# Re-budgeting of the small SBUF buffers and the Q ring, with a new order for the QKV block products and the fill rate

A Trainium2 kernel in Tile, reviewed for correctness before it was run.

## The reference

~~~python
import numpy as np
import jax
import jax.numpy as jnp
def _softmax(x, axis=-1):
    return jax.nn.softmax(x, axis=axis)
def _gelu(x):
    return jax.nn.gelu(x, approximate=True)
def _silu(x):
    return jax.nn.silu(x)
def _sigmoid(x):
    return jax.nn.sigmoid(x)
def _layernorm(x, axis=-1, eps=1e-05):
    m = jnp.mean(x, axis=axis, keepdims=True)
    v = jnp.var(x, axis=axis, keepdims=True)
    return (x - m) / jnp.sqrt(v + eps)
def _scatter_add(tgt, idx, src, axis=0):
    return tgt.at[idx].add(src)
def _segment_sum(src, seg, n):
    return jax.ops.segment_sum(src, seg, n)
kernel_name = 'mk_decoder_preln_d1_seqx_r4_af1ab0'
def setup_inputs(seed: int=0):
    np.random.seed(seed)
    _w = jnp.asarray
    def _rec_inputs():
        import jax
        import jax.numpy as jnp
        _rk = jax.random.key(seed)
        x = -0.000125 + 0.9999 * jax.random.normal(jax.random.fold_in(_rk, 1), (2, 512, 1024), jnp.float32)
        _lenS = 512 - jax.random.randint(jax.random.fold_in(_rk, 7), (2,), 0, max(1, 512 // 4) + 1, jnp.int32)
        _lenS2 = 1024 - jax.random.randint(jax.random.fold_in(_rk, 8), (2,), 0, max(1, 1024 // 4) + 1, jnp.int32)
        _ctx_4096P = jax.random.normal(jax.random.fold_in(_rk, 11), (2, 16, 1024), jnp.float32)
        _ctx_4096c = jax.random.dirichlet(jax.random.fold_in(_rk, 511), 0.3 * jnp.ones((16,), jnp.float32), (2, 1024))
        _ctx_4096t = jnp.einsum('bsk,bkd->bsd', _ctx_4096c, _ctx_4096P)
        _ctx_4096t = _ctx_4096t * jax.lax.rsqrt(jnp.mean(jnp.square(_ctx_4096t)) + 1e-12) * 0.953939
        ctx_4096 = -5.72187e-05 + 0.999849 * (_ctx_4096t + 0.3 * jax.random.normal(jax.random.fold_in(_rk, 611), (2, 1024, 1024), jnp.float32))
        return (x, ctx_4096)
    x, ctx_4096 = _rec_inputs()
    def _L0_attn_setup():
        import jax, jax.numpy as jnp
        import numpy as np
        import math
        D_MODEL = 1024
        NUM_HEADS = 32
        NUM_KV_HEADS = 8
        HEAD_DIM = D_MODEL // NUM_HEADS
        GROUP = NUM_HEADS // NUM_KV_HEADS
        SEQ_LEN = 512
        BATCH = 2
        ROPE_THETA = 10000.0
        def apply_rope(x, start_pos=0):
            b, h, s, hd = x.shape
            inv_freq = 1.0 / ROPE_THETA ** (jnp.arange(0, hd, 2, dtype=jnp.float32) / hd)
            pos = jnp.arange(start_pos, start_pos + s, dtype=jnp.float32)
            ang = pos[:, None] * inv_freq[None, :]
            cos = jnp.cos(ang).astype(x.dtype)
            sin = jnp.sin(ang).astype(x.dtype)
            xr = x[..., 0::2]
            xi = x[..., 1::2]
            out_r = xr * cos - xi * sin
            out_i = xr * sin + xi * cos
            return jnp.stack([out_r, out_i], axis=-1).reshape(b, h, s, hd)
        key = jax.random.key(seed)
        ks = jax.random.split(key, 5)
        qkv_dim = HEAD_DIM * (NUM_HEADS + 2 * NUM_KV_HEADS)
        scale = 1.0 / math.sqrt(D_MODEL)
        return {'x': jax.random.normal(ks[0], (BATCH, SEQ_LEN, D_MODEL), jnp.float32), 'w_qkv': jax.random.normal(ks[1], (qkv_dim, D_MODEL), jnp.float32) * scale, 'b_qkv': jax.random.normal(ks[2], (qkv_dim,), jnp.float32) * 0.01, 'w_o': jax.random.normal(ks[3], (D_MODEL, D_MODEL), jnp.float32) * scale, 'b_o': jax.random.normal(ks[4], (D_MODEL,), jnp.float32) * 0.01}
    _L0_attn_all = _L0_attn_setup()
    _L0_attn_in = {k: v for k, v in _L0_attn_all.items() if k in ('w_qkv', 'b_qkv', 'w_o', 'b_o')}
    del _L0_attn_all
    def _L0_xattn_setup():
        import jax, jax.numpy as jnp
        import numpy as np
        QMIN = 0.0
        QMAX = 255.0
        def fake_quant(x, scale, zp):
            s = scale.reshape(())
            z = zp.reshape(())
            q = jnp.clip(jnp.round(x / s + z), QMIN, QMAX)
            return (q - z) * s
        key = jax.random.key(seed)
        k1, k2 = jax.random.split(key)
        B, M, K, N = (4, 512, 1024, 1024)
        x1 = jax.random.normal(k1, (B, M, K), dtype=jnp.float32)
        x2 = jax.random.normal(k2, (B, K, N), dtype=jnp.float32)
        x1_scale = jnp.full((1,), 8.0 / 255.0, dtype=jnp.float32)
        x1_zp = jnp.full((1,), 128.0, dtype=jnp.float32)
        x2_scale = jnp.full((1,), 8.0 / 255.0, dtype=jnp.float32)
        x2_zp = jnp.full((1,), 128.0, dtype=jnp.float32)
        return {'x1': x1, 'x2': x2, 'x1_scale': x1_scale, 'x1_zp': x1_zp, 'x2_scale': x2_scale, 'x2_zp': x2_zp}
    _L0_xattn_all = _L0_xattn_setup()
    _L0_xattn_in = {k: v for k, v in _L0_xattn_all.items() if k in ('x1_scale', 'x1_zp', 'x2_scale', 'x2_zp')}
    del _L0_xattn_all
    def _L0_ffn_setup():
        import jax, jax.numpy as jnp
        import numpy as np
        import math
        B, S, IN, OUT = (4, 512, 1024, 1024)
        E, R, K = (8, 64, 128)
        SCALE = 64.0 / 64.0
        MULTIPLIER = 1.0
        key = jax.random.key(seed)
        ks = jax.random.split(key, 6)
        return {'x': jax.random.normal(ks[0], (B, S, IN), jnp.float32), 'W_org': jax.random.normal(ks[1], (OUT, IN), jnp.float32) * 0.02, 'lora_down': jax.random.normal(ks[2], (E, IN, R), jnp.float32) * 0.02, 'lora_up': jax.random.normal(ks[3], (E, R, OUT), jnp.float32) * 0.02, 'lora_keys': jax.random.normal(ks[4], (E, K), jnp.float32), 'Wq': jax.random.normal(ks[5], (K, IN), jnp.float32) * 0.02}
    _L0_ffn_all = _L0_ffn_setup()
    _L0_ffn_in = {k: v for k, v in _L0_ffn_all.items() if k in ('W_org', 'lora_down', 'lora_up', 'lora_keys', 'Wq')}
    del _L0_ffn_all
    return {'x': x, 'ctx_4096': ctx_4096, 'L0_attn_w_qkv': _L0_attn_in['w_qkv'], 'L0_attn_b_qkv': _L0_attn_in['b_qkv'], 'L0_attn_w_o': _L0_attn_in['w_o'], 'L0_attn_b_o': _L0_attn_in['b_o'], 'L0_xattn_x1_scale': _L0_xattn_in['x1_scale'], 'L0_xattn_x1_zp': _L0_xattn_in['x1_zp'], 'L0_xattn_x2_scale': _L0_xattn_in['x2_scale'], 'L0_xattn_x2_zp': _L0_xattn_in['x2_zp'], 'L0_ffn_W_org': _L0_ffn_in['W_org'], 'L0_ffn_lora_down': _L0_ffn_in['lora_down'], 'L0_ffn_lora_up': _L0_ffn_in['lora_up'], 'L0_ffn_lora_keys': _L0_ffn_in['lora_keys'], 'L0_ffn_Wq': _L0_ffn_in['Wq']}
def reference(x, ctx_4096, L0_attn_w_qkv, L0_attn_b_qkv, L0_attn_w_o, L0_attn_b_o, L0_xattn_x1_scale, L0_xattn_x1_zp, L0_xattn_x2_scale, L0_xattn_x2_zp, L0_ffn_W_org, L0_ffn_lora_down, L0_ffn_lora_up, L0_ffn_lora_keys, L0_ffn_Wq):
    import jax
    import jax.numpy as jnp
    def _L0_attn_ref(x, w_qkv, b_qkv, w_o, b_o):
        import jax, jax.numpy as jnp
        import numpy as np
        import math
        D_MODEL = 1024
        NUM_HEADS = 32
        NUM_KV_HEADS = 8
        HEAD_DIM = D_MODEL // NUM_HEADS
        GROUP = NUM_HEADS // NUM_KV_HEADS
        SEQ_LEN = 512
        BATCH = 2
        ROPE_THETA = 10000.0
        def apply_rope(x, start_pos=0):
            b, h, s, hd = x.shape
            inv_freq = 1.0 / ROPE_THETA ** (jnp.arange(0, hd, 2, dtype=jnp.float32) / hd)
            pos = jnp.arange(start_pos, start_pos + s, dtype=jnp.float32)
            ang = pos[:, None] * inv_freq[None, :]
            cos = jnp.cos(ang).astype(x.dtype)
            sin = jnp.sin(ang).astype(x.dtype)
            xr = x[..., 0::2]
            xi = x[..., 1::2]
            out_r = xr * cos - xi * sin
            out_i = xr * sin + xi * cos
            return jnp.stack([out_r, out_i], axis=-1).reshape(b, h, s, hd)
        bs, seq_len, d_model = x.shape
        qkv = x @ w_qkv.T + b_qkv
        q_dim = NUM_HEADS * HEAD_DIM
        kv_dim = NUM_KV_HEADS * HEAD_DIM
        q, k, v = jnp.split(qkv, [q_dim, q_dim + kv_dim], axis=-1)
        q = q.reshape(bs, seq_len, NUM_HEADS, HEAD_DIM).transpose(0, 2, 1, 3)
        k = k.reshape(bs, seq_len, NUM_KV_HEADS, HEAD_DIM).transpose(0, 2, 1, 3)
        v = v.reshape(bs, seq_len, NUM_KV_HEADS, HEAD_DIM).transpose(0, 2, 1, 3)
        q = apply_rope(q, 0)
        k = apply_rope(k, 0)
        k = jnp.repeat(k, GROUP, axis=1)
        v = jnp.repeat(v, GROUP, axis=1)
        scores = jnp.einsum('bhqd,bhkd->bhqk', q, k) / math.sqrt(HEAD_DIM)
        causal = jnp.tril(jnp.ones((seq_len, seq_len), dtype=bool))
        scores = jnp.where(causal[None, None, :, :], scores, jnp.float32(-1e+20))
        attn = jax.nn.softmax(scores, axis=-1)
        out = jnp.einsum('bhqk,bhkd->bhqd', attn, v)
        out = out.transpose(0, 2, 1, 3).reshape(bs, seq_len, d_model)
        return out @ w_o.T + b_o
    def _L0_xattn_ref(x1, x2, x1_scale, x1_zp, x2_scale, x2_zp):
        import jax, jax.numpy as jnp
        import numpy as np
        QMIN = 0.0
        QMAX = 255.0
        def fake_quant(x, scale, zp):
            s = scale.reshape(())
            z = zp.reshape(())
            q = jnp.clip(jnp.round(x / s + z), QMIN, QMAX)
            return (q - z) * s
        q1 = fake_quant(x1, x1_scale, x1_zp)
        q2 = fake_quant(x2, x2_scale, x2_zp)
        return jnp.matmul(q1, q2)
    def _L0_ffn_ref(x, W_org, lora_down, lora_up, lora_keys, Wq):
        import jax, jax.numpy as jnp
        import numpy as np
        import math
        B, S, IN, OUT = (4, 512, 1024, 1024)
        E, R, K = (8, 64, 128)
        SCALE = 64.0 / 64.0
        MULTIPLIER = 1.0
        base = jnp.einsum('bsi,oi->bso', x, W_org)
        q = jnp.einsum('bi,ki->bk', x.mean(axis=1), Wq)
        scores = jnp.einsum('bk,ek->be', q, lora_keys) / math.sqrt(K)
        coeffs = jax.nn.softmax(scores, axis=-1)
        h = jnp.einsum('bsi,eir->bser', x, lora_down)
        delta = jnp.einsum('be,bser,ero->bso', coeffs, h, lora_up)
        return base + delta * (SCALE * MULTIPLIER)
    x = x + _L0_attn_ref(_layernorm(x, axis=-1), L0_attn_w_qkv, L0_attn_b_qkv, L0_attn_w_o, L0_attn_b_o)
    x = x + _L0_xattn_ref(_layernorm(x, axis=-1), ctx_4096, L0_xattn_x1_scale, L0_xattn_x1_zp, L0_xattn_x2_scale, L0_xattn_x2_zp)
    x = x + _L0_ffn_ref(_layernorm(x, axis=-1), L0_ffn_W_org, L0_ffn_lora_down, L0_ffn_lora_up, L0_ffn_lora_keys, L0_ffn_Wq)
    return x
_drawn_inputs = setup_inputs
def setup_inputs(seed=0):
    import zlib
    import numpy as np
    out = dict(_drawn_inputs(seed))
    spreads = {}
    factors = {'L0_attn_b_qkv': 3.943,
     'L0_attn_b_o': 4.196,
     'L0_ffn_lora_down': 8.0,
     'L0_ffn_lora_up': 8.0,
     'L0_ffn_lora_keys': 8.0,
     'L0_ffn_Wq': 8.0}
    for name, (base, spread) in spreads.items():
        noise = np.random.default_rng([zlib.crc32(name.encode()), seed]).standard_normal(out[name].shape)
        drawn = base * np.exp(spread * noise) if base else spread * noise
        out[name] = jnp.asarray(drawn.astype(out[name].dtype))
    for name, factor in factors.items():
        out[name] = (out[name] * factor).astype(out[name].dtype)
    return out
~~~

## The kernel before

This version passed the check below.

Parts that the change does not touch are left out, as marked.

~~~python
import math
from contextlib import ExitStack
import concourse.bass as bass
import concourse.tile as tile
from concourse import mybir
from concourse.masks import make_identity
from concourse._compat import with_exitstack
F32 = mybir.dt.float32
BF16 = mybir.dt.bfloat16
AF = mybir.ActivationFunctionType
ALU = mybir.AluOpType
AX = mybir.AxisListType
P = 128
B, S, D = 2, 512, 1024
NH, NKV, HD = 32, 8, 32
CTX = 1024
E, R = 8, 64
KD = 128
NT = S // P
NK = D // P
NC = NH * HD // P
KV = NKV * HD
EPS = 1e-5
QMIN, QMAX = 0.0, 255.0
ROUND = 1.5 * 2.0**23
MASKED = -1e20
BIG = 3.0e38
HALF = 128.0
EXP_AND_LOG = 6
QBUFS = 11
IN_ORDER = {
    getattr(mybir.EngineType, n) for n in ('PE', 'DVE', 'Activation', 'Pool')
}
NS = 3
QUERIES = ((3,), (2,), (1, 0))
KEYS = ((0,), (1,), (2, 3))
SLOT_S = (2.7, 0.0, 2.9)
SLOT_T = (1.4, 2.2, 1.8)
FILL_1 = 113
FILL_2 = 80.0
class Regions:
    def __init__(self):
        self.parts = []
    def latest(self, part, engine=None):
        p0, p1, f0, f1 = part
        return max(
            (
                e[4]
                for e in self.parts
                if e[0] < p1 and p0 < e[1] and e[2] < f1 and f0 < e[3] and e[5] != engine
            ),
            default=0.0,
        )
    def last(self):
        return max((e[4] for e in self.parts), default=0.0)
    def add(self, part, us, engine):
        p0, p1, f0, f1 = part
        self.parts = [
            e
            for e in self.parts
            if not (p0 <= e[0] and e[1] <= p1 and f0 <= e[2] and e[3] <= f1 and e[4] <= us)
        ]
        self.parts.append((p0, p1, f0, f1, us, engine))
def _free(ap):
    n = 1
    for _, size in ap.ap[1:]:
        n *= size
    return n
def _part(ap):
    step, rows = ap.ap[0]
    width = 1 + sum((size - 1) * stride for stride, size in ap.ap[1:])
    row, col = divmod(ap.offset, step) if step else (0, ap.offset)
    return row, row + rows, col, col + width
class Clocks:
    SMALL = 0.22
    FIXED = {"BNStats": 0.60, "BNStatsAggregate": 0.24, "StreamShuffle": 0.76, "Reciprocal": 0.25}
    def __init__(self, nc):
        self.nc = nc
        self.seen = 0
        self.at = {"PE": 0.0, "DVE": 0.0, "Activation": 0.0, "Pool": 0.0, "DMA": 0.0}
        self.written = {}
# ... lines 82 to 86 left out
    def tile(self, group, bufs, name):
        slots = self.slots.setdefault(group, [])
        self.catch_up()
        if len(slots) == bufs:
            old = min(slots, key=lambda n: self.used.get(n, 1 << 60))
            slots.remove(old)
            self.before[name] = old
        slots.append(name)
        self.written[name], self.read[name] = Regions(), Regions()
    def when(self, ap):
# ... lines 97 to 106 left out
    def add(self, ins):
# ... lines 108 to 169 left out
        for name, part in sources:
            self.read[name].add(part, done or end, engine)
        self.log(ins, engine, names, start)
    def log(self, *_):
        pass
@with_exitstack
# ... lines 176 to 195 left out
):
# ... lines 197 to 209 left out
    class Pool:
        def __init__(self, of, name, bufs):
            self.of, self.name, self.bufs = of, name, bufs
        def tile(self, shape, dtype, tag=None, bufs=None, name=None):
            more = {} if bufs is None else {"bufs": bufs}
            t = self.of.tile(shape, dtype, tag=tag, name=name, **more)
            clocks.tile((self.name, tag), bufs or self.bufs, t.name)
            return t
    def pool(name, bufs, on=stack, **kw):
        return Pool(on.enter_context(tc.tile_pool(name=name, bufs=bufs, **kw)), name, bufs)
    PSUM = bass.MemoryType.PSUM
# ... lines 221 to 224 left out
    xnp = pool("xn", 2)
    small = pool("small", 2)
    ps_mm = pool("ps_mm", 3, space=PSUM)
    attn = ExitStack()
    kvp = pool("kv", 2, attn)
    qtp = pool("qt", QBUFS, attn)
    rope = pool("rope", 1, attn)
    ptp = pool("pt", 1, attn)
# ... lines 233 to 236 left out
    def constant(shape, name, dtype=F32):
        return const.tile(shape, dtype, tag=name, name=name)
    def load_x(dst, i):
        nc.sync.dma_start(dst, x[i * P : (i + 1) * P, :])
    xt = [xres.tile([P, D], F32, tag=f"x{t}", name=f"x0_{t}") for t in range(NT)]
# ... lines 242 to 266 left out
    for i in range(2):
        m = constant([P, NT, 4, 32], f"terms{i}", BF16)
        nc.gpsimd.memset(m, 0.0)
        terms.append(m)
    def load_tiles(src, name, cols, per, width, where):
        rows = src.shape[0]
        tiles = []
        for j in range(rows // P // per):
# ... lines 275 to 277 left out
            )
            tiles.append(w)
        return lambda k: tiles[k // per][:, k % per, :]
    def load_rows(src, name, where):
        n = src.shape[1]
        return load_tiles(src, name, slice(0, n), 1024 // n, n, where)
    def ring_a(shape, name, dtype=F32):
        return ring.tile(shape, dtype, tag="a", bufs=4, name=name)
    def ring_b(shape, name, dtype=F32):
        return ring.tile(shape, dtype, tag="b", bufs=8, name=name)
# ... lines 288 to 290 left out
    def mm(shape, name, dtype=F32):
# ... lines 292 to 296 left out
        return mm_pools[mm_count[0] % len(mm_pools)].tile(shape, dtype, tag="mm", name=name)
# ... lines 298 to 302 left out
    def moments(src, name):
        st = small.tile([P, 2, 6], F32, tag="bnst", bufs=4, name=f"st_{name}")
        for h in range(2):
            nc.vector.bn_stats(st[:, h, :], src[:, h * 512 : (h + 1) * 512])
        mv = small.tile([P, 2], F32, tag="mv", bufs=4, name=f"mv_{name}")
        nc.vector.bn_aggr(mv, st.rearrange("p a b -> p (a b)"))
        rstd = small.tile([P, 1], F32, tag="rstd", bufs=4, name=f"rstd_{name}")
# ... lines 310 to 330 left out
    LEAD = 0.6
# ... lines 332 to 361 left out
    def force(key):
        while key not in done:
            name = next(n for n in sorted(lanes) if any(h.key == key for h in lanes[n]))
            hop = lanes[name][0]
            if hop.can and not hop.can():
                name = next(n for n in sorted(lanes) if not lanes[n][0].can or lanes[n][0].can())
            take(name)
    queue = []
    credit = [0.0]
    at = [0.0]
    last_resort = [iter(())]
    weighted = [0]
    attended = [0]
    def step():
        i = next((i for i, (key, _) in enumerate(queue) if may_start(key)), 0)
        queue.insert(0, queue.pop(i))
        key, gen = queue[0]
        begun.add(key)
        try:
            us = next(gen)
            if us is None:
                return False
            credit[0] -= us
            dispatch()
        except StopIteration:
            queue.pop(0)
            finish(key)
        return True
    begun = set()
    q_live = [0]
    def may_start(key):
        if key == "post":
            return attended[0] >= NC - 1
        if key in begun:
            return True
        if key[0] == "values" and not ready(("vT", 0, 1) if key[1] == 0 else ("vT", 1, 0)):
            return False
        return all(k in done for k in after(key)) and q_live[0] + new_tiles(key) <= QBUFS
    def after(key):
        if key[0] == "second":
            return [("first", 2)]
        if key[0] == "third":
            return [("second", c) for c in (("k", 0), (1, "v"), (2, 3))[key[1]]]
        if key[0] == "values":
            return [("third", 1) if key[1] else ("second", "v")]
        return []
    def new_tiles(key):
        if key[0] == "first":
            return 6
        return 0 if key[0] != "second" or key[1] == "k" else 1 if key[1] == "v" else 2
    def any_may():
        return any(may_start(key) for key, _ in queue)
    def fill(us):
        credit[0] += us
        while credit[0] > 0 and any_may():
            if not step():
                credit[0] = min(credit[0], 3.0)
                break
    def hold(us):
        while clocks.now("PE") + 0.45 < us:
            if not (any_may() and step()) and next(last_resort[0], None) is None:
                break
    def need(key):
        while key not in done:
            if any(hop.key == key for hops in lanes.values() for hop in hops):
                force(key)
            else:
                step()
    def minus_(out_, a_, b_):
        nc.vector.tensor_tensor(out_, a_, b_, ALU.subtract)
    free = [False]
    xn_free = [2]
    a1_free = [2]
    def take_xn():
        assert xn_free[0] > 0
        xn_free[0] -= 1
    def give_xn():
        xn_free[0] += 1
    swap = [i ^ 1 for i in range(32)]
    xT, kTs, vs, qTs, wo = {}, {}, {}, {}, []
    def rotate(dst, src, bias_col, key):
        name = "_".join(map(str, key))
        bias = bqk_sb[:, bias_col : bias_col + 1]
        bias_swapped = bsw_sb[:, bias_col : bias_col + 1]
        sh = []
        def first():
            sh.append(rope.tile([P, S], F32, tag="sh", name=f"sh_{name}"))
            nc.vector.stream_shuffle(sh[0], src, swap)
        def second():
            nc.vector.scalar_tensor_tensor(sh[0], sh[0], bias_swapped, sin_sb, ALU.add, ALU.mult)
        def third():
# ... lines 453 to 455 left out
        lane(
            (0, "rope"),
            Hop("DVE", first, lambda: [src]),
            Hop("DVE", second),
            Hop("DVE", third),
            Hop("DVE", fourth, key=key, made=lambda: [dst]),
        )
    LOW, HIGH = slice(0, NK // 2), slice(NK // 2, NK)
    WHOLE = slice(0, S)
    COLUMNS = ("k", 0, 1, "v", 2, 3)
    left, right = {}, {}
    vT = {}
    def new_q(name):
        assert q_live[0] < QBUFS
        q_live[0] += 1
        return qtp.tile([P, S], F32, tag="qT", name=name)
    def place(col, b, half):
        if col == "k":
            if b not in kTs:
                kTs[b] = kvp.tile([P, 2, S], F32, tag="kT", name=f"kT{b}")
            return kTs[b][:, half, :]
        if col == "v":
            if b not in vs:
                vs[b] = kvp.tile([P, NT, KV], F32, tag="v", name=f"v{b}")
# ... lines 480 to 494 left out
    def add(col, dst, ps, other, key, bias=None, in_mm=True):
# ... lines 496 to 502 left out
        if in_mm:
            unread.append(key)
        lane((0, "rope"), Hop("DVE", piece, lambda: [ps, other], key=key, made=lambda: [dst]))
    def quarter(ps, weight, xs_, part=WHOLE):
# ... lines 507 to 516 left out
    def g_kept(c, part=WHOLE, bank=None):
# ... lines 518 to 521 left out
        if bank is None:
            unread.append(key)
        lane(
            (0, "rope"),
            Hop("Activation", lambda: nc.scalar.copy(dst, src), lambda: [src], key=key),
        )
    def g_first(c, part=WHOLE, bank=None):
        ps = mm([P, S], f"pj_{c}_2") if bank is None else bank
        yield from quarter(ps, left[c][:, HIGH, :], xT[0][1], part)
# ... lines 531 to 536 left out
    def g_second(c):
# ... lines 538 to 543 left out
        add(c, both, ps, both, ("U2", c))
        if c == COLUMNS[-1]:
            force(("T", c, 4))
            give_xn()
# ... lines 548 to 557 left out
    def g_third(cols):
# ... lines 559 to 572 left out
        for c in cols:
            if isinstance(c, int):
                for _ in range(2):
                    k = len(wo)
                    wo_k = ring_b([P, D], f"wo{k}")
                    nc.sync.dma_start(wo_k, woT[k * P : (k + 1) * P, :])
                    wo.append(wo_k)
    def g_values(b, halves_):
        banks = []
        for half in halves_:
            force(("vT", b, half) if not (b and half) else ("U7", "v"))
            src = place("v", b, half)
            ps = mm([P, NT, P], f"tv{b}_{half}")
            for t in range(NT):
                nc.tensor.transpose(ps[:, t, :], src[:, t * P : (t + 1) * P], ident)
                yield 0.11
            banks.append(ps)
        for half, ps in zip(halves_, banks):
            evacuate(vs[b][:, :, half * P : (half + 1) * P], ps)
# ... lines 592 to 594 left out
    def weight_sums(c):
        i = COLUMNS.index(c)
        low, high = left[c][:, LOW, :], left[c][:, HIGH, :]
        other_low, other_high = right[c][:, LOW, :], right[c][:, HIGH, :]
        def second():
            if not t2s:
                take_xn()
                t2s.append(xnp.tile([P, 2, NK // 2, P], F32, tag="xn", name="t2"))
            t2[c] = t2s[0][:, i % 2, :, :]
            of_pool(t2[c], other_high, low)
        def fourth():
            of_pool(high, high, t2[c])
        may = lambda: xn_free[0] > 0 if i == 0 else i == 1 or ("P6", COLUMNS[i - 2]) in done
        lane(
            (3, "T"),
            Hop("Pool", lambda: of_pool(low, other_low, low), lambda: [low, other_low], key=("T", c, 1)),
            Hop("Pool", second, lambda: [other_high], may, ("T", c, 2), lambda: [t2[c]]),
            Hop("Pool", lambda: of_pool(other_low, other_high, other_low), key=("T", c, 3)),
            Hop("Pool", fourth, key=("T", c, 4)),
# ... lines 614 to 617 left out
    def sums_of_x():
        n = NK // 2
        oT[0] = act.tile([P, NC, S], F32, tag="act", name="oT0")
        x_sums.append(oT[0][:, NC - n :, :])
        (a11, a12), (a21, a22), s2 = xT[0], xT[1], x_sums[0]
        for k in range(n):
# ... lines 624 to 690 left out
    x1_raw = act.tile([P, NT, D], F32, tag="act", name="x1_raw")
    for t in range(NT):
        load_x(x1_raw[:, t, :], NT + t)
    load_kv(right["k"], 1)
    load_q(right[0], 4)
# ... lines 696 to 705 left out
    def load_bo(name):
        t = xnp.tile([P, D], F32, tag="xn", name=name)
# ... lines 708 to 714 left out
    xT[0] = halves(act.tile([P, NK, S], F32, tag="act", name="xT0"))
    xn0 = []
    def norm_x0(t):
        xn0.append(xnp.tile([P, D], F32, tag="xn", name=f"xn_a{t}"))
# ... lines 719 to 728 left out
    banks = ps_sc.tile([P, 4, S], F32, tag="sc", name="first_kv")
    def first_kv(part):
        for half, gen in ((0, g_kept), (1, g_first)):
            for i, c in enumerate("kv"):
                run(gen(c, part, banks[:, 2 * half + i, :]))
# ... lines 734 to 740 left out
    nc.vector.stream_shuffle(bsw_sb, bqk_sb, swap)
    x1_moments = [moments(x1_raw[:, t, :], f"a{NT + t}") for t in range(2)]
    first_kv(slice(2 * P, S))
    def norm_x1(t):
        normal(x1_raw[:, t, :], x1_raw[:, t, :], *x1_moments[t])
    norm_x1(0)
    norm_x1(1)
    x1_moments += [moments(x1_raw[:, t, :], f"a{NT + t}") for t in range(2, NT)]
    bo_sb = load_bo("bo0")
    def among(a, b, n_a, n_b):
        gens = [(a, n_a), (b, n_b)]
        while gens:
# ... lines 753 to 758 left out
            else:
                gens.append((gen, n))
    xT[1] = [act.tile([P, NK // 2, S], F32, tag="half", name=f"xT1_{h}") for h in range(2)]
    def g_x1(ts):
        for t in ts:
            yield from transpose_f32(xT[1], t, x1_raw[:, t, :], f"a{NT + t}")
    weight_sums("k")
    run(g_kept(0))
    norm_x1(2)
    norm_x1(3)
    run(among(g_first(0), g_x1(range(NT // 2)), 1, 4))
    need(("k", 0, 0))
    run(g_values(0, [0]))
# ... lines 772 to 774 left out
    def bias_lane(b, x_tiles, load):
        got = []
        def begin():
            take_xn()
            got.append(load())
        def add(t):
            add_bo(x_tiles[t], got[0])
            if t == NT - 1:
                give_xn()
        lane((4, "bias"), Hop("Activation", begin, can=lambda: xn_free[0] > 0))
        for t in range(NT):
            lane(
                (4, "bias"),
# ... lines 788 to 811 left out
    def scores(g, j):
        b, c = divmod(g, NC)
        if g not in stats:
            stats[g] = small.tile([P, NT, 4, 2], F32, tag="stats", name=f"stats{g}")
        sc = ps_sc.tile([P, 4, S], F32, tag="sc", name=f"sc{g}_{j}")
        parts = []
        at_col = 0
        for t in QUERIES[j]:
            klen = (t + 1) * P
            part = slice(at_col, at_col + klen)
            at_col += klen
            parts.append((t, klen, part))
            for s in range(4):
                nc.tensor.matmul(
                    sc[:, s, part],
                    qTs[b, c][row(s), t * P : (t + 1) * P],
                    kTs[b][row(s), c // 4, :klen],
                    start=True,
                    stop=True,
                )
        last_sc[0] = sc
        for s in range(4):
            for t, klen, part in parts:
                ms = msp.tile([P, S], F32, tag="ms", name=f"ms{g}_{t}_{s}")
                least = stats[g][:, t, s, 0:1]
                nc.vector.tensor_tensor_reduce(
                    out=ms[:, :klen],
                    in0=sc[:, s, part],
                    in1=mask[:, S - klen :],
                    scale=-scale,
                    scalar=BIG,
                    op0=ALU.add,
                    op1=ALU.min,
                    accum_out=least,
                )
                nc.scalar.activation(
                    ms[:, :klen],
                    ms[:, :klen],
                    AF.Exp,
                    bias=least,
                    scale=-1.0,
                    accum_out=stats[g][:, t, s, 1:2],
                )
    def split(g):
        st = stats.pop(g)
        least, total = st[:, :, :, 0], st[:, :, :, 1]
        log = small.tile([P, NT, 4], F32, tag="log", name=f"log{g}")
        ratio = small.tile([P, NT, 4], F32, tag="ratio", name=f"ratio{g}")
        nc.scalar.activation(log, total, AF.Ln)
        nc.scalar.activation(ratio, log, AF.Exp, scale=-1.0)
        nc.gpsimd.tensor_tensor(least, least, log, ALU.subtract)
        nc.vector.tensor_tensor(ratio, ratio, total, ALU.mult)
        nc.vector.tensor_scalar(ratio, ratio, 1.0, None, ALU.subtract)
        nc.gpsimd.tensor_tensor(least, least, ratio, ALU.subtract)
        nc.gpsimd.tensor_scalar(least, least, 1.0 / scale, None, ALU.mult)
        term = terms[g % 2]
        nc.gpsimd.tensor_copy(term[:, :, :, 0], least)
        nc.gpsimd.tensor_tensor(least, least, term[:, :, :, 0], ALU.subtract)
        nc.gpsimd.tensor_copy(term[:, :, :, 1], least)
        nc.gpsimd.tensor_tensor(term[:, :, :, 2], least, term[:, :, :, 1], ALU.subtract)
    def turn_terms(g):
        ps = mm([P, NT, P], f"tm{g}", BF16)
        for t in range(NT):
            nc.tensor.transpose(
                ps[:, t, :], terms[g % 2][:, t, :, :].rearrange("p a b -> p (a b)"), identb
            )
        mT[g] = rows.tile([P, S], BF16, tag="mT", name=f"mT{g}")
        nc.scalar.copy(mT[g], ps.rearrange("p a b -> p (a b)"))
    def weights(g, j):
        b, c = divmod(g, NC)
        sc = ps_sc.tile([P, 4, S], F32, tag="sc", name=f"st{g}_{j}")
        parts = []
        n = 0
        for kb in KEYS[j]:
            parts.append((kb, slice(n, n + S - kb * P)))
            n += S - kb * P
        for kb, part in parts:
            for s in range(4):
                nc.tensor.matmul(
                    sc[:, s, part],
                    kTs[b][row(s), c // 4, kb * P : (kb + 1) * P],
                    qTs[b, c][row(s), kb * P :],
                    start=True,
                    stop=False,
                )
            for s in range(4):
                nc.tensor.matmul(
                    sc[:, s, part],
                    onesb[32 * s : 32 * s + 3, :],
                    mT[g][32 * s : 32 * s + 3, kb * P :],
# ... lines 902 to 905 left out
        pt = ptp.tile([P, 4, n], F32, tag=f"pt{j}", name=f"pt{g}_{j}")
# ... lines 907 to 921 left out
    def attend(g):
        b, c = divmod(g, NC)
        pv = ps_pv.tile([P, S], F32, tag="pv", name=f"pv{g}")
        for j in range(NS):
            pt, parts = pts.pop((g, j))
            for kb, part in parts:
                for s in range(4):
                    h = 4 * (c // 4) + s
                    nc.tensor.matmul(
# ... lines 931 to 933 left out
                        start=(kb == 0),
                        stop=(kb == NT - 1),
                    )
        if b not in oT:
            oT[b] = act.tile([P, NC, S], F32, tag="act", name=f"oT{b}")
# ... lines 939 to 1006 left out
    def g_columns(b):
        corr[b] = const.tile([P, D], F32, tag="corr", name=f"corr{b}")
# ... lines 1009 to 1031 left out
    def quantize_rows(b, t):
# ... lines 1033 to 1037 left out
        def multipliers(for_act):
            mean, rstd = got["m"]
            nc.vector.tensor_scalar(rstd, rstd, inv_s[:, 0:1], None, ALU.mult)
            off = got["off"] = small.tile([P, 1], F32, tag="off", bufs=4, name=f"off_{name}")
# ... lines 1042 to 1046 left out
        def new_x():
            take_xn()
            got["x"] = xnp.tile([P, D], F32, tag="xn", name=f"xn_{name}")
        def new_a():
            a1_free[0] -= 1
            a1[b, t] = small.tile([P, D], BF16, tag="a1", name=f"a1_{name}")
            got["t"] = small.tile([P, 1], F32, tag="total", bufs=NT, name=f"total_{name}")
# ... lines 1054 to 1089 left out
        else:
# ... lines 1091 to 1096 left out
            ]
        hops.append(
            Hop("DVE", corrected, lambda: [got["t"], corr[b]], lambda: ("cs", b) in done, ("fixed", b, t))
        )
        lane((2, "rows", b, t), *hops)
    def g_turn_a(b, t):
        force(("a1", b, t))
        if b not in q1T:
            q1T[b] = act.tile([P, NK, S], BF16, tag="half", name=f"q1T{b}")
        ps = mm([P, NK, P], f"ta{b}_{t}", BF16)
        for k in range(NK):
            nc.tensor.transpose(ps[:, k, :], a1[b, t][:, k * P : (k + 1) * P], identb)
            yield 0.06
        evacuate(q1T[b][:, :, t * P : (t + 1) * P], ps)
        a1_free[0] += 1
    x3 = {}
    def norm_rows(b, t):
        got = {}
        def begin():
            got["m"] = moments(xs[b][t], f"c{b}_{t}")
        def end():
            take_xn()
            x3[b, t] = xnp.tile([P, D], F32, tag="xn", name=f"xn_c{b}_{t}")
            normal(x3[b, t], xs[b][t], *got["m"])
        lane(
            (1, "norm", b, t),
            Hop("DVE", begin, lambda: [xs[b][t]], lambda: ("fixed", b, t) in done),
            Hop(
                "DVE",
                end,
                lambda: [got["m"][1]],
                lambda: xn_free[0] > 0,
                ("x3", b, t),
                lambda: [x3[b, t]],
            ),
        )
    xsum = []
    def g_turn_x(b, t):
        force(("x3", b, t))
        if b not in x3T:
            x3T[b] = act.tile([P, NK, S], F32, tag="act", name=f"x3T{b}")
        yield from transpose_f32(halves(x3T[b]), t, x3.pop((b, t)), f"c{b}_{t}")
        give_xn()
    def sum_tokens(b, h):
        part = slice(h * NK // 2, (h + 1) * NK // 2)
        if not xsum:
            xsum.append(small.tile([P, B, NK], F32, tag="xsum", name="xsum"))
        nc.vector.tensor_reduce(xsum[0][:, b, part], x3T[b][:, part, :], AX.X, ALU.add)
    coefs = {}
    NE = E * R // P
    kscale = 1.0 / (S * math.sqrt(KD))
    def g_route(wqf):
        psq = mm([P, B], "psq")
        for k in range(NK):
            nc.tensor.matmul(psq, wqf(k), xsum[0][:, :, k], start=(k == 0), stop=(k == NK - 1))
            yield 0.25
        qcol = small.tile([P, B], F32, tag="qcol", name="qcol")
        nc.vector.tensor_copy(qcol, psq)
        for b in range(B):
            qrep = small.tile([P, P], F32, tag="a1", name=f"qrep{b}")
            nc.vector.tensor_scalar(qrep, onesb, qcol[:, b : b + 1], None, ALU.mult)
            coefs[b] = qrep
    def g_route2():
        for b in range(B):
            pss = mm([P, E], f"pss{b}")
            nc.tensor.matmul(pss, coefs[b], keys_sb, start=True, stop=True)
            yield 0.3
            rmax = small.tile([P, 1], F32, tag="rmax", name=f"rmax{b}")
            nc.vector.tensor_reduce(rmax, pss, AX.X, ALU.max)
            nc.vector.tensor_scalar(rmax, rmax, -kscale, None, ALU.mult)
            ex = small.tile([P, E], F32, tag="ex", name=f"ex{b}")
            rden = small.tile([P, 1], F32, tag="rden", name=f"rden{b}")
            nc.scalar.activation(ex, pss, AF.Exp, bias=rmax, scale=kscale, accum_out=rden)
            nc.vector.reciprocal(rden, rden)
            coef = small.tile([P, NE], F32, tag="coef", name=f"coef{b}")
            pairs = ex.rearrange("p (j e) -> p j e", e=2)
            for e in range(2):
                half = slice(e * R, (e + 1) * R)
                nc.vector.tensor_scalar(
                    coef[half, :], pairs[half, :, e], rden[half, :], None, ALU.mult
                )
            coefs[b] = coef
    tail = {}
    tiles = range(NT)
    units = []
    w = {}
    def unit(key, deps, fn):
        units.append((key, deps, fn))
    def load(key, deps, fn, chunks):
        def run():
            w[key[0]] = fn()
            made[key] = lambda: [w[key[0]](k) for k in range(chunks)]
            return iter(())
        unit(key, deps, run)
    made = {}
    def all_of(name, b):
        return [(name, b, t, h) for t in tiles for h in range(2)]
    def W(b, t, h):
        yield from g_tokens(b, t, h, [(oT[b][:, k, :], wo[k]) for k in range(NC)], "wo", "")
        if h:
            quantize_rows(b, t)
    def C(b, t):
        for h in range(2):
            yield from g_tokens(
                b, t, h, [(q1T[b][:, k, :], q2_of(b, k)) for k in range(NK)], "ct", "ctx"
            )
        norm_rows(b, t)
    sums = {}
    def right_sums(quarter, shape, n, name):
        made = {}
        def of(t, k):
            return made[t][k // 2][:, k % 2, :]
        def two(t):
            made[t] = [tail["t"](shape, f"{name}{t}_{i}") for i in range((n + 1) // 2)]
        def first(k):
            if k == 0:
                two(1)
            minus_(of(1, k), quarter(0, 1, k), quarter(0, 0, k))
        def second(k):
            if k == 0:
                two(2)
# ... lines 1218 to 1220 left out
        def fourth(k):
            if k == 0:
                two(4)
            minus_(of(4, k), quarter(1, 0, k), of(2, k))
        makers = [[lambda k=k, f=f: f(k) for k in range(n)] for f in (first, second, third, fourth)]
        return makers, lambda t: lambda k: of(t, k)
    PAUSE = 0.0
# ... lines 1228 to 1315 left out
    def store(b, t, cols):
        i = b * NT + t
        nc.sync.dma_start(out[i * P : (i + 1) * P, cols], xs[b][t][:, cols])
    def hidden_by_quarters():
# ... lines 1320 to 1332 left out
        def add(i, j, h, src, first):
            if (i, j) not in hs:
                hs[i, j] = ring_b([P, 2, S], f"hs{i}_{j}")
            dst = hs[i, j][:, h, :]
            coef = coefs[i][:, 2 * j + h : 2 * j + h + 1]
            if first:
                nc.scalar.activation(dst, src, AF.Copy, scale=coef)
            else:
                nc.vector.scalar_tensor_tensor(dst, src, coef, dst, ALU.mult, ALU.add)
        makers, t_ = right_sums(quarter, [P, 2, 256], n, "td")
        s_ = [act.tile([P, n, S], F32, tag="half", name=f"sh{i}") for i in range(2)]
# ... lines 1344 to 1349 left out
    def up_by_quarters():
        n = NE // 2
        a_ = lambda i, j: hs[i, j]
        quarter = lambda i, j, k: w["up"](i * n + k)[:, j * 512 : (j + 1) * 512]
# ... lines 1354 to 1423 left out
                    break
            else:
                if not free[0]:
                    yield None
                    continue
                i = soonest()
                key, deps, fn = units[i]
                for d in deps:
                    force(d)
            units.pop(i)
            yield from run_unit(key, fn)
    def soonest():
        while True:
            could = [
                (max(done[d] for d in deps), i)
                for i, (_, deps, _) in enumerate(units)
                if all(d in done for d in deps)
            ]
            if could:
                return min(could)[1]
            before = sum(len(hops) for hops in lanes.values())
            dispatch(1e3)
            if sum(len(hops) for hops in lanes.values()) == before:
                take(sorted(lanes)[0])
    SMALL = ("A", "C", "X", "cs", "S", "R1", "R2", "qf", "down")
    def run_unit(key, fn):
        for us in fn():
            if us != PAUSE:
                yield us
                continue
            small_ones = True
            while small_ones:
                small_ones = False
                for i, (other, deps, other_fn) in enumerate(units):
                    if other[0] in SMALL and all(ready(d) for d in deps):
                        units.pop(i)
                        yield from run_unit(other, other_fn)
                        small_ones = True
                        break
        finish(key, made[key]() if key in made else ())
    def other_q():
        yield from among(g_kept(1), g_x1(range(NT // 2, NT)), 1, 4)
        yield from g_kept(2)
        yield from g_kept(3)
        sums_of_x()
        for c in (1, 2, 3):
            yield from g_first(c)
        for c in COLUMNS[1:]:
            weight_sums(c)
    queue.append((("first", 2), other_q()))
    for c in COLUMNS:
        queue.append((("second", c), g_second(c)))
        if c == 2:
            queue.append((("values", 0), g_values(0, [1])))
    queue += [(("third", 0), g_third(("k", 0))), (("third", 1), g_third((1, "v")))]
    queue += [(("third", 2), g_third((2, 3))), (("values", 1), g_values(1, [0, 1]))]
    q2_tiles = {}
    def q2_of(b, k):
        if (b, k // 2) not in q2_tiles:
            q2_tiles[b, k // 2] = (ring_a if b == 0 else tail["q2"])(
                [P, 2, D], f"q2_{b}_{k // 2}", BF16
            )
        return q2_tiles[b, k // 2][:, k % 2, :]
    def place_of(b):
        if b:
            return lambda k: True
        return lambda k: ("third", k // 4) in done
    fill(3.0)
    credit[0] = 0.0
    last = B * NC
    second_product = []
    def second():
        second_product.extend(
            (
                yield from rows_product("wo", 1)(
                    2, oT[1][:, : NK // 2, :256], lambda k: wo[k][:, :512]
                )
            )
        )
    beside = second()
    slots = sum(SLOT_S) + sum(SLOT_T)
    rate = FILL_1 / (NC * slots + SLOT_S[0] + SLOT_T[0] + SLOT_S[1] + SLOT_T[1])
    for g in range(last + 1):
        for j in range(NS):
            at[0] = g + j / NS
            if g == last:
                last_resort[0] = beside
            if g == NC + 1 and j == 2:
                rate = FILL_2 / ((NC - 1) * slots + SLOT_S[2] + SLOT_T[2])
            if g < last:
                if j == 0:
                    need(("q", g))
                    if g == NC // 2:
                        need(("k", 0, 1))
                    if g == NC:
# ... lines 1519 to 1522 left out
            if j == 1 and g > 1:
                if g - 2 == NC // 2:
                    for key in [("second", c) for c in COLUMNS] + [("values", 0)]:
                        need(key)
                if g - 2 == NC:
# ... lines 1528 to 1544 left out
        if g == 2:
            bias_lane(0, xt, lambda: bo_sb)
            def begin_ctx0():
                take_xn()
                take_xn()
                raws = [xnp.tile([P, D], F32, tag="xn", name=f"ctx_raw{i}") for i in range(2)]
                load_ctx(0, raws, place_of(0), give_xn)
            lane((3, "ctx"), Hop("DVE", begin_ctx0, can=lambda: xn_free[0] == 2))
        if g == NC - 1:
            xs[0] = xt
            chain_units(0, all_of("W", 0))
            w_units(0)
            queue.append(("post", g_post()))
    weights(last - 1, NS - 1)
    def run_some(n):
# ... lines 1560 to 1569 left out
    def in_tail(tag, bufs):
        return lambda shape, name, dtype=F32: tailp.tile(shape, dtype, tag=tag, bufs=bufs, name=name)
# ... lines 1572 to 1576 left out
    xs[1] = []
    for t in range(NT):
        xi = tail_x([P, D], f"x1_{t}")
        load_x(xi, NT + t)
        xs[1].append(xi)
    half = NK // 2
    quarters_of = lambda weight: lambda i, j, k: weight((1 - i) * half + k)[:, j * 512 : (j + 1) * 512]
    wo_makers, wo_t = right_sums(quarters_of(lambda k: wo[k]), [P, 2, 512], half, "to")
    sums["S"] = act.tile([P, 2, half, 256], F32, tag="half", name="S")
# ... lines 1586 to 1616 left out
    def org_rows(i):
        for k in range(i * NK // 2, (i + 1) * NK // 2):
            wk_ = ring_b([P, D], f"worg{k}")
            nc.sync.dma_start(wk_, worgT[k * P : (k + 1) * P, :])
            org.append(wk_)
    org = []
    org_sums = []
# ... lines 1624 to 1634 left out
    def base_unit(b):
        hooks = {}
        if b == 0:
            of = quarters_of(lambda k: org[k])
            makers, t_ = right_sums(of, [P, 2, 512], NK // 2, "tb")
            org_sums.append(t_)
            sums_lane(makers, "tb", lambda k: [org[k], org[NK // 2 + k]])
            hooks = {
# ... lines 1643 to 1653 left out
    def g_sums():
        for b in range(B):
            for h in range(2):
                key = {"key": ("xsum",), "made": lambda: [xsum[0]]} if b and h else {}
                lane(
                    (5, "xsum"),
                    Hop("DVE", lambda b=b, h=h: sum_tokens(b, h), lambda b=b: [x3T[b]], **key),
                )
        return iter(())
    unit(("S",), [("X", b, t) for b in range(B) for t in tiles], g_sums)
    unit(("R1",), [("xsum",), ("qf",)], lambda: g_route(w["qf"]))
    made["R1",] = lambda: [coefs[b] for b in range(B)]
    unit(("R2",), [("R1",)], g_route2)
# ... lines 1667 to 1671 left out
    unit(("U",), [("H",)], up_unit)
    queue.append(("post", g_post()))
    while queue:
        step()
_OUTS = [((B * S, D), "float32")]
def _layout(i):
# ... lines 1678 to 1685 left out
    cos = np.tile(np.repeat(np.cos(ang), 2, axis=0), (P // HD, 1))
    sign = np.tile(np.array([-1.0, 1.0], f32), P // 2)[:, None]
    sin = np.tile(np.repeat(np.sin(ang), 2, axis=0), (P // HD, 1)) * sign
# ... lines 1689 to 1710 left out
def kernel(**inputs):
# ... lines 1712 to 1719 left out
    for name, a in arrays.items():
        args.append(nc.dram_tensor(name, a.shape, _mybir.dt.from_np(a.dtype), kind="ExternalInput").ap())
    for i, (shape, dtype) in enumerate(_OUTS):
        dt = _mybir.dt.from_np(_np.dtype(dtype))
        args.append(nc.dram_tensor(f"out_{i}_dram", shape, dt, kind="ExternalOutput").ap())
# ... lines 1725 to 1729 left out
~~~

## The change

The change lets the seven-product QKV projection run all of its "second" products before any "third" one. It moves the first product of column 1 and the batch-0 value transposes earlier, and it lowers the fill rate during the first batch's attention. Holding more query tiles at once needs a twelfth `qT` buffer of 2 KiB per partition. Single buffers for the softmax logarithms and for the routing tiles give back part of that space.

~~~diff
--- before.py
+++ after.py
@@ -26,18 +26,18 @@
 MASKED = -1e20
 BIG = 3.0e38
 HALF = 128.0
 EXP_AND_LOG = 6
-QBUFS = 11
+QBUFS = 12
 IN_ORDER = {
     getattr(mybir.EngineType, n) for n in ('PE', 'DVE', 'Activation', 'Pool')
 }
 NS = 3
 QUERIES = ((3,), (2,), (1, 0))
 KEYS = ((0,), (1,), (2, 3))
 SLOT_S = (2.7, 0.0, 2.9)
 SLOT_T = (1.4, 2.2, 1.8)
-FILL_1 = 113
+FILL_1 = 100
 FILL_2 = 80.0
 class Regions:
     def __init__(self):
         self.parts = []
@@ -400,9 +400,9 @@
     def after(key):
         if key[0] == "second":
             return [("first", 2)]
         if key[0] == "third":
-            return [("second", c) for c in (("k", 0), (1, "v"), (2, 3))[key[1]]]
+            return [("second", c) for c in COLUMNS]
         if key[0] == "values":
             return [("third", 1) if key[1] else ("second", "v")]
         return []
     def new_tiles(key):
@@ -854,10 +854,10 @@
                 )
     def split(g):
         st = stats.pop(g)
         least, total = st[:, :, :, 0], st[:, :, :, 1]
-        log = small.tile([P, NT, 4], F32, tag="log", name=f"log{g}")
-        ratio = small.tile([P, NT, 4], F32, tag="ratio", name=f"ratio{g}")
+        log = small.tile([P, NT, 4], F32, tag="log", bufs=1, name=f"log{g}")
+        ratio = small.tile([P, NT, 4], F32, tag="ratio", bufs=1, name=f"ratio{g}")
         nc.scalar.activation(log, total, AF.Ln)
         nc.scalar.activation(ratio, log, AF.Exp, scale=-1.0)
         nc.gpsimd.tensor_tensor(least, least, log, ALU.subtract)
         nc.vector.tensor_tensor(ratio, ratio, total, ALU.mult)
@@ -1139,9 +1139,9 @@
         give_xn()
     def sum_tokens(b, h):
         part = slice(h * NK // 2, (h + 1) * NK // 2)
         if not xsum:
-            xsum.append(small.tile([P, B, NK], F32, tag="xsum", name="xsum"))
+            xsum.append(small.tile([P, B, NK], F32, tag="xsum", bufs=1, name="xsum"))
         nc.vector.tensor_reduce(xsum[0][:, b, part], x3T[b][:, part, :], AX.X, ALU.add)
     coefs = {}
     NE = E * R // P
     kscale = 1.0 / (S * math.sqrt(KD))
@@ -1149,9 +1149,9 @@
         psq = mm([P, B], "psq")
         for k in range(NK):
             nc.tensor.matmul(psq, wqf(k), xsum[0][:, :, k], start=(k == 0), stop=(k == NK - 1))
             yield 0.25
-        qcol = small.tile([P, B], F32, tag="qcol", name="qcol")
+        qcol = small.tile([P, B], F32, tag="qcol", bufs=1, name="qcol")
         nc.vector.tensor_copy(qcol, psq)
         for b in range(B):
             qrep = small.tile([P, P], F32, tag="a1", name=f"qrep{b}")
             nc.vector.tensor_scalar(qrep, onesb, qcol[:, b : b + 1], None, ALU.mult)
@@ -1160,16 +1160,16 @@
         for b in range(B):
             pss = mm([P, E], f"pss{b}")
             nc.tensor.matmul(pss, coefs[b], keys_sb, start=True, stop=True)
             yield 0.3
-            rmax = small.tile([P, 1], F32, tag="rmax", name=f"rmax{b}")
+            rmax = small.tile([P, 1], F32, tag="rmax", bufs=1, name=f"rmax{b}")
             nc.vector.tensor_reduce(rmax, pss, AX.X, ALU.max)
             nc.vector.tensor_scalar(rmax, rmax, -kscale, None, ALU.mult)
-            ex = small.tile([P, E], F32, tag="ex", name=f"ex{b}")
-            rden = small.tile([P, 1], F32, tag="rden", name=f"rden{b}")
+            ex = small.tile([P, E], F32, tag="ex", bufs=1, name=f"ex{b}")
+            rden = small.tile([P, 1], F32, tag="rden", bufs=1, name=f"rden{b}")
             nc.scalar.activation(ex, pss, AF.Exp, bias=rmax, scale=kscale, accum_out=rden)
             nc.vector.reciprocal(rden, rden)
-            coef = small.tile([P, NE], F32, tag="coef", name=f"coef{b}")
+            coef = small.tile([P, NE], F32, tag="coef", bufs=1, name=f"coef{b}")
             pairs = ex.rearrange("p (j e) -> p j e", e=2)
             for e in range(2):
                 half = slice(e * R, (e + 1) * R)
                 nc.vector.tensor_scalar(
@@ -1462,19 +1462,20 @@
                         break
         finish(key, made[key]() if key in made else ())
     def other_q():
         yield from among(g_kept(1), g_x1(range(NT // 2, NT)), 1, 4)
+        yield from g_first(1)
         yield from g_kept(2)
         yield from g_kept(3)
         sums_of_x()
-        for c in (1, 2, 3):
-            yield from g_first(c)
+        yield from g_first(2)
+        yield from g_first(3)
         for c in COLUMNS[1:]:
             weight_sums(c)
     queue.append((("first", 2), other_q()))
     for c in COLUMNS:
         queue.append((("second", c), g_second(c)))
-        if c == 2:
+        if c == "v":
             queue.append((("values", 0), g_values(0, [1])))
     queue += [(("third", 0), g_third(("k", 0))), (("third", 1), g_third((1, "v")))]
     queue += [(("third", 2), g_third((2, 3))), (("values", 1), g_values(1, [0, 1]))]
     q2_tiles = {}
~~~

## The check

The check is the build for the chip, then a run in the instruction-level simulator with its race detector on. The run must end, and the outputs must be finite and agree with the reference within bounds. The ways it can end:

A. it passes
B. a data race: two accesses to the same memory (SBUF, PSUM or DRAM) that nothing orders, a PSUM bank conflict among them
C. a semaphore race: a wait that different increments can meet, or an increment or clear that is not ordered with a wait and can change what the wait sees
D. deadlock or hang: instructions wait on each other for ever, whether the build finds the cycle, the simulator stops, or the run times out
E. NaN or inf turns up in an output or on the way
F. wrong values: finite, but they differ from the reference by more than the check allows
G. a read of memory that was never written or still holds another tile's data, or an access out of bounds
H. the build refuses the kernel: no space, an operand or instruction that the hardware rules do not allow, or a check of the builder such as low-precision accumulation
I. the chip stops the program with an error

## The review, before the run

**Single-buffered small tiles.** `small = pool("small", 2)` gave each of these tags two slots; eight tags now have one. For each tag, the question is whether an older tile is still to be read when the next one is first written.

- `log` and `ratio`: one tile of each per `split(g)`. The last reads are the Pool subtracts inside the same call. The next group's `AF.Ln` or `AF.Exp` waits for them, and nothing in between needs the new tile. Safe.
- `xsum` and `qcol`: each is allocated once. Safe.
- `rmax`, `ex`, `rden`: two tiles each, one per batch. Batch 0's last reads are its `Exp` and its `coef` multiplies, all traced before batch 1's first writes. Safe.
- `coef`: also two tiles, but with a different lifetime. `g_route2` ends each trip with `coefs[b] = coef`, and both tiles outlive the loop.

`hidden_by_quarters` later reads `coefs[i][:, 2 * j + h : 2 * j + h + 1]` for both batches. The reads are `nc.scalar.activation(dst, src, AF.Copy, scale=coef)` and the DVE `scalar_tensor_tensor`. This unit needs the finished coefficients, so its code comes after all of R2.

With `bufs=1`, two tiles must be live and there is one slot. The first DVE write of `coef1` needs `coef0` released. `coef0` is released only after its last reader, a scaling in H traced after that write. If DVE keeps code order, the write of `coef1` stands in front of the DVE adds that would free its slot, and the cycle closes.

Reordering could run the batch-0 scalings first. Two things speak against it. The kernel names PE, DVE, Activation and Pool in `IN_ORDER`, and its hand-made schedule depends on order; the code that uses the set is not shown. H also shares products between the batches, so banks awaiting a batch-1 scaling stay occupied while batch 0 needs more products. The old two slots had neither problem. The saving here is 16 bytes per partition before padding.

Tile orders slot reuse, so this should appear as a slot deadlock at build, before any stale coefficient could be read.

**Space.** The added `qT` tile costs 512 × 4 = 2048 bytes per partition. Raw savings are 64 + 64 + 64 + 8 + 4 + 32 + 4 + 16 = 256 bytes, somewhat more with padding. The remainder must come from existing slack, which the excerpt does not show.

**Query tiles.** `new_q` asserts `q_live[0] < QBUFS`. `step()` falls back to index 0 when nothing may start, so `need` could push past the gate. All seconds are forced at g = 6, j = 1. Sixteen Q tiles less about five retired leaves 11. One V tile may be held until `("values", 0)`, giving 12. So 12 is plausible but exact. Moving `("values", 0)` directly after `"v"` helps, and its start is still gated on `("vT", 0, 1)`.

**Order of the products.** `g_first(1)` now precedes `sums_of_x()`. It reads `xT[0][1]` and `left[1][:, HIGH, :]`. In the old order it read the same operands after that call, which rewrites `xT[0][1]` only once `("first", 2)` is done and does not touch `left[1]`, so reading earlier is safe. `g_kept(2)` and `g_kept(3)` still precede the sums. `oT[0]`, whose upper half holds `x_sums`, is still guarded by the forced seconds before the writes of group 4.

**Thirds.** `after` requires all `COLUMNS`. No second depends on a third, so there is no Python-level cycle. The `wo` loads remain after their thirds, and `place_of(0)` still waits for the third.

**PSUM, semaphores, numerics.** Start and stop flags, bank shapes and the arithmetic are unchanged. Tile makes all semaphores. `FILL_1` alters only interleaving. The `a1` tag used for `qrep` keeps two slots, enough for both batches.

**Least trusted place:** `coef = small.tile([P, NE], F32, tag="coef", bufs=1, ...)`.

A 8%, B 1%, C 1%, D 77%, E 1%, F 2%, G 2%, H 7%, I 1%.

Forecast: D.

## The result

The version deadlocked.

~~~text
DeadlockException: Deadlock detected!
Tile coef1_4452 (needed by I-4453, InstTensorScalarPtr from kernel.py::1175) is waiting for a slot of tag 'coef' of pool 'small' (bufs=1); all of that tag's slots are held by coef0_4440.
If the tiles on a line above must be live at the same time, raise bufs= for their tag or give some of them another tag.
  line 1726, in kernel: with _tile.TileContext(nc) as tc:
~~~

## The repair

A later version passed the same check. Against the failing version:

~~~diff
--- before.py
+++ after.py
@@ -30,19 +30,19 @@
 QBUFS = 12
 IN_ORDER = {
     getattr(mybir.EngineType, n) for n in ('PE', 'DVE', 'Activation', 'Pool')
 }
 NS = 3
 QUERIES = ((3,), (2,), (1, 0))
 KEYS = ((0,), (1,), (2, 3))
 SLOT_S = (2.7, 0.0, 2.9)
 SLOT_T = (1.4, 2.2, 1.8)
-FILL_1 = 100
+FILL_1 = 108
 FILL_2 = 80.0
 class Regions:
     def __init__(self):
         self.parts = []
     def latest(self, part, engine=None):
         p0, p1, f0, f1 = part
         return max(
             (
                 e[4]
@@ -1162,19 +1162,19 @@
             nc.tensor.matmul(pss, coefs[b], keys_sb, start=True, stop=True)
             yield 0.3
             rmax = small.tile([P, 1], F32, tag="rmax", bufs=1, name=f"rmax{b}")
             nc.vector.tensor_reduce(rmax, pss, AX.X, ALU.max)
             nc.vector.tensor_scalar(rmax, rmax, -kscale, None, ALU.mult)
             ex = small.tile([P, E], F32, tag="ex", bufs=1, name=f"ex{b}")
             rden = small.tile([P, 1], F32, tag="rden", bufs=1, name=f"rden{b}")
             nc.scalar.activation(ex, pss, AF.Exp, bias=rmax, scale=kscale, accum_out=rden)
             nc.vector.reciprocal(rden, rden)
-            coef = small.tile([P, NE], F32, tag="coef", bufs=1, name=f"coef{b}")
+            coef = small.tile([P, NE], F32, tag="coef", name=f"coef{b}")
             pairs = ex.rearrange("p (j e) -> p j e", e=2)
             for e in range(2):
                 half = slice(e * R, (e + 1) * R)
                 nc.vector.tensor_scalar(
                     coef[half, :], pairs[half, :, e], rden[half, :], None, ALU.mult
                 )
             coefs[b] = coef
     tail = {}
     tiles = range(NT)
~~~

## Which parts matter

Each of these was run through the same check:

- only the part of the repair at lines 39 to 39 (from `FILL_1 = 100`) of the failing version: deadlocked, as before
- only the part of the repair at lines 1171 to 1171 (from `coef = small.tile([P, NE], F32, tag="coef", bufs=1, name=f"coef{b}")`) of the failing version: passed the check

## Why

**The fault.** The cause is `coef = small.tile([P, NE], F32, tag="coef", bufs=1, name=f"coef{b}")`. Before the change this tag took the default of `small = pool("small", 2)`, which is two slots. The change left one.

`g_route2` runs its loop twice, for b = 0 and b = 1. Each trip makes one `coef` tile and ends with `coefs[b] = coef`. The loop reads neither tile after that. The shown reader is in `hidden_by_quarters`: `coef = coefs[i][:, 2 * j + h : 2 * j + h + 1]`, which feeds either the `AF.Copy` activation or the `scalar_tensor_tensor`. The dependency list of that unit is left out, but it has to follow R2, because until R2 ends `coefs[1]` still holds a `qrep` tile. So both tiles are live together. Two live tiles need two slots.

**Order of events, in code order.**
1. Trip b = 0 writes `coef0`, which takes the only slot of the tag. This is the holder.
2. Trip b = 1 writes `coef1` with `nc.vector.tensor_scalar(` at line 1175. This is the waiter, and it needs the slot of `coef0`.
3. The scalings in `hidden_by_quarters` read `coef0` for i = 0. Only after the last of them can `coef0` be released.

So the write in step 2 waits for a release that depends on step 3, and step 3 stands later in the code. The scheduler never gets the step 3 readers done while step 2 waits, and the build stops. The message names this pair: `coef1_4452` is "waiting for a slot of tag 'coef' of pool 'small' (bufs=1)", and "all of that tag's slots are held by coef0_4440".

**What the message does not settle.** It names waiter and holder, but not the edge that holds the step 3 readers behind step 2. Part of those readers are DVE adds traced after the DVE write of `coef1`, so an in-order DVE would close the cycle. Banks or `hs` buffers waiting for batch 1 scalings could close it too. The use of `IN_ORDER` and much of `hidden_by_quarters` are left out above, so the choice between these stays open.

**The repair.** Removing `bufs=1` from the `coef` line gives the tag its two slots again. `coef1` then takes the second slot at its first write, and `coef0` may live until its last scaling. The run with only this line passed the check. It is a cure: slots now match the tiles that are live together, and no check is relaxed.

`FILL_1 = 108` has nothing to do with the fault. That part alone deadlocked as before, and the version without it but with the `coef` line passed. In the code shown, `FILL_1` enters `rate` alone, the rate at which filler work is interleaved.

The rest of the change is cleared for this check, because it stays in the passing version: `QBUFS = 12`, the new `after` rule for thirds, the new order in `other_q`, the earlier place of `("values", 0)` in the queue, and `bufs=1` on `log`, `ratio`, `xsum`, `qcol`, `rmax`, `ex` and `rden`. Those tags either have one tile in all, or have every shown read of a tile traced before the next tile of the tag is first written.

The space given up by the repair is small. `NE` is 8 · 64 / 128 = 4, so a `coef` tile holds 16 bytes per partition before padding. The run shows that the second slot still fits beside twelve `qT` tiles.

## On a chip

No program came out of this build, so nothing reached a chip and no harm there is shown. The fault is a real shortage of slots rather than a checker's objection: by the code, putting both tiles in one place without the wait would overwrite batch 0's coefficients before the scalings read them (not run).

## The review in hindsight

The review named the line and the letter. The deciding step was to ask, for each tag cut to one slot, when the last read of the older tile comes. That separated `coef` from `rmax`, `ex` and `rden`, which are made in the same loop: "both tiles outlive the loop" follows from `coefs[b] = coef` and the later `coefs[i]` reads. It then put holder, waiter and releasing reader in code order and predicted a slot deadlock at build, which is what the message reports.

It also weighed whether reordering could run the batch 0 scalings first. Its answer there is the softest part. "H also shares products between the batches, so banks awaiting a batch-1 scaling stay occupied" is stated as a fact, although the lines that assign products to batches are left out, and the tool's message does not confirm that edge. The DVE order was put as a condition, which suits the evidence better.

The worries over space and over `QBUFS` were left open with low odds; the passing run with those lines unchanged closes them for this check.

## What to carry to other kernels

When a change cuts the slots of a tag, count the tiles of that tag that are live together, and take a tile's end of life from its last access, read or write, anywhere in the kernel, not from the end of the loop that makes it. A tile stored in a dictionary or list for a later stage outlives its trip, so a tag filled once per trip needs at least as many slots as there are entries live together. Neighbouring tags in one loop can differ: here `rmax`, `ex` and `rden` pass with one slot and `coef` needs two.
